# A change to a kernel

A Trainium2 kernel in raw Bass. Each change is traced through the code before it is run; then its result is given, and at the end why.

## The inputs

The reference program's inputs, by name, type and shape:

~~~text
L0_attn_x: float32 [2, 2048, 256]
L0_attn_Wq: float32 [256, 256]
L0_attn_bq: float32 [256]
L0_attn_Wk: float32 [256, 256]
L0_attn_bk: float32 [256]
L0_attn_Wv: float32 [256, 256]
L0_attn_bv: float32 [256]
L0_attn_Wo: float32 [256, 256]
L0_attn_bo: float32 [256]
L0_ffn_wqkv: float32 [2, 256, 1536]
L0_ffn_q_scale: float32 [2, 64]
L0_ffn_k_scale: float32 [2, 64]
L0_ffn_wo: float32 [2, 512, 256]
L0_ffn_ln_g: float32 [2, 256]
L0_ffn_ln_b: float32 [2, 256]
L0_ffn_w1: float32 [2, 256, 1364]
L0_ffn_b1: float32 [2, 1364]
L0_ffn_w2: float32 [2, 682, 256]
L0_ffn_b2: float32 [2, 256]
~~~

## The kernel

This version passes the check below. Parts that the changes do not touch are left out, as marked.

~~~python
from contextlib import ExitStack
import concourse.bass as bass
import numpy as np
from concourse import mybir
F32 = mybir.dt.float32
BF16 = mybir.dt.bfloat16
F32R = mybir.dt.float32r
ACT = mybir.ActivationFunctionType
ALU = mybir.AluOpType
AX = mybir.AxisListType
P = 128
B, T, C = 2, 2048, 256
NT = B * T // P
TB = T // P
# ... lines 15 to 28 left out
class Step:
# ... lines 30 to 36 left out
    def first(self, d):
# ... lines 38 to 48 left out
    def on(self, sem, per_step, when=lambda step: True):
# ... lines 50 to 55 left out
        for sem, per_step, when in self.sems.values():
# ... lines 57 to 60 left out
def walk(waiter, segments, tiles):
    t, skipped = segments[0][0], 0
    for first, steps, turns in segments:
        assert first == t + skipped
# ... lines 65 to 77 left out
def project_phase(nc, ins, x_sb, V1, qk_dram, ident, identb):
    with ExitStack() as ctx:
        sb = lambda n, s, d=F32: ctx.enter_context(nc.sbuf_tensor(n, s, d))
        ps = lambda n, s, d=F32: ctx.enter_context(nc.psum_tensor(n, s, d))
        sem = nc.alloc_semaphore
# ... lines 83 to 119 left out
        CHUNKS = (slice(0, 1), slice(1, 4), slice(4, TB), slice(TB, NT))
        FIRST_OF_CHUNK = {chunk.start: c for c, chunk in enumerate(CHUNKS)}
# ... lines 122 to 127 left out
        def _(sp):
            for c, here in enumerate(CHUNKS):
                b = here.start // TB
                sp.dma_start(x_sb[:, here], x_tiles[:, b, here.start - b * TB:here.stop - b * TB]).then_inc(x_loaded[c], 16)
            for g in range(NT // GROUP):
                b, tokens = g * GROUP // TB, slice(g * GROUP % TB * P, (g * GROUP % TB + GROUP) * P)
                sp.wait_ge(qkT_split, GROUP * (g + 1))
                for part, tile in enumerate((hiT, loT)):
                    for c in range(4):
                        heads = slice(b * H1 + c % 2 * (H1 // 2), b * H1 + (c % 2 + 1) * (H1 // 2))
# ... lines 138 to 187 left out
        def _(pool):
# ... lines 189 to 191 left out
            for t in steps:
# ... lines 193 to 198 left out
                if exists(t):
                    if t == 0:
                        pool.wait_ge(sin_loaded, 16)
                    pool.wait_ge(cos_done, t + 1)
                    v = qk[:, t % 2].rearrange("p (h s d) -> p h s d", s=2, d=HD)
                    o = qk_sin[:, t % 2].rearrange("p (h s d) -> p h s d", s=2, d=HD)
                    for half in range(2):
                        sn = sin_sb[:, t % TB, half, :].unsqueeze(1).to_broadcast([P, 2 * H1, HD])
                        last = nc.gpsimd.tensor_tensor(out=o[:, :, half], in0=v[:, :, 1 - half], in1=sn, op=ALU.mult)
                    last.then_inc(sin_done, 1)
        @block.tensor
        def _(pe):
            pe.wait_ge(ident_made, 3)
            pe.wait_ge(ones_made, 1)
            for t in steps:
                if exists(t + 1):
                    pe.wait_ge(xn_made, t + 2)
                    for k in range(NC):
                        last = nc.tensor.transpose(psT[:, (t + 1) % 2, k * P:(k + 1) * P], xn[:, (t + 1) % 4, k * P:(k + 1) * P], ident[:])
                    last.then_inc(xT_in_psum, 1)
                if exists(t):
                    s = t % 2
                    if t == 0:
                        pe.wait_ge(w_split, 1)
                    pe.wait_ge(xT_split, t + 1)
                    if t >= 2:
                        pe.wait_ge(cos_done, t - 1)
                        pe.wait_ge(v_copied, t - 1)
                    for out, columns, done in ((psQK[:, s], slice(0, 2 * C), None), (psV[:, s, 0:C], slice(2 * C, 3 * C), proj_done)):
                        for n, part in enumerate((bias_hi, bias_lo)):
                            nc.tensor.matmul(out, ones_row[0:1, :], part[0:1, columns], start=(n == 0), stop=False)
                        for k in range(NC):
                            for n, (x_part, w_part) in enumerate(((xT_hi, w_hi), (xT_hi, w_lo), (xT_lo, w_hi))):
                                last = nc.tensor.matmul(out, x_part[:, s, k * P:(k + 1) * P], w_part[:, k, columns],
                                                        start=False, stop=(k == NC - 1 and n == 2))
                    last.then_inc(proj_done, 1)
                if exists(t - 2):
                    v = t - 2
                    pe.wait_ge(rot_done, v + 1)
                    if v >= 2:
                        pe.wait_ge(qkT_split, v - 1)
                    for c in range(4):
                        last = nc.tensor.transpose(psR[:, v % 2, c * P:(c + 1) * P], qk_rot[:, v % 2, c * P:(c + 1) * P], ident[:])
                    last.then_inc(qkT_in_psum, 1)
        @block.scalar
        def _(act):
            act.dma_start(w_sb[:], ins["wqkv1"].rearrange("(k p) n -> p k n", p=P)).then_inc(weights_loaded, 16)
            act.dma_start(bias_sb[:], ins["bqkv1"].partition_broadcast(P)).then_inc(bias_loaded, 16)
            act.dma_start(cos_sb[:], ins["cos1"].rearrange("(t p) d -> p t d", p=P)).then_inc(cos_loaded, 16)
            act.dma_start(sin_sb[:], ins["sin1"].rearrange("(t p) (s d) -> p t s d", p=P, s=2)).then_inc(sin_loaded, 16)
            for t in steps:
                if exists(t + 1):
                    s = (t + 1) % 2
                    act.wait_ge(xT_in_psum, t + 2)
                    nc.scalar.copy(xT_hi[:, s], psT[:, s, 0:C]).then_inc(xT_rounded, 1)
                if exists(t + 2):
                    s = (t + 2) % 4
                    act.wait_ge(nmr_made, t + 3)
                    nc.scalar.activation(xn[:, s], x_sb[:, t + 2, :], ACT.Identity, bias=nmr[:, s:s + 1], scale=rstd[:, s:s + 1]).then_inc(xn_made, 1)
                if t == -2:
                    act.wait_ge(weights_loaded, 16)
                    nc.scalar.copy(w_hi[:], w_sb[:]).then_inc(w_rounded, 1)
                    act.wait_ge(bias_loaded, 16)
                    nc.scalar.copy(bias_hi[:], bias_sb[:]).then_inc(w_rounded, 1)
                if exists(t):
                    b, s = t // TB, t % 2
                    act.wait_ge(proj_done, t + 1)
                    if t >= 2:
                        act.wait_ge(sin_done, t - 1)
                    nc.scalar.copy(qk[:, s], psQK[:, s]).then_inc(qk_copied, 1)
                    nc.scalar.copy(V1[:, b * H1:(b + 1) * H1, t % TB, :], psV[:, s, 0:C].rearrange("p (h d) -> p h d", h=H1)).then_inc(v_copied, 1)
                if exists(t - 2):
                    v = t - 2
                    g, at = v // GROUP, v % GROUP
                    act.wait_ge(qkT_in_psum, v + 1)
                    if g >= 2 and at == 0:
                        act.wait_ge(stored[g % 2], 16 * STORES * (g // 2))
                    nc.scalar.copy(hiT[:, g % 2, :, at * P:(at + 1) * P], psR[:, v % 2].rearrange("p (c t) -> p c t", c=4)).then_inc(qkT_rounded, 1)
SPLIT_ROWS = 3 * D1
SCORE_ROWS = SPLIT_ROWS + 2
SECOND = P // 2
# ... lines 280 to 288 stand in the diff
ROWS_STEP, OUT_STEP = TB - 3, 3
def mask_and_shift(nc, pool, mask_sb, shift_sb):
    mask_made, shift_made = nc.alloc_semaphore("mask_made"), nc.alloc_semaphore("shift_made")
    nc.gpsimd.memset(shift_sb[:], 0.0).then_inc(shift_made, 1)
    pool.wait_ge(shift_made, 1)
    nc.gpsimd.affine_select(out=shift_sb[:, 0], in_=shift_sb[:, 0], compare_op=ALU.not_equal, fill=1.0,
                            base=1, pattern=[[-1, P]], channel_multiplier=1)
    nc.gpsimd.affine_select(out=shift_sb[:, 1], in_=shift_sb[:, 1], compare_op=ALU.not_equal, fill=1.0,
                            base=-(P - 1), pattern=[[-1, P]], channel_multiplier=1)
    nc.gpsimd.memset(mask_sb[:], 0.0).then_inc(mask_made, 1)
    pool.wait_ge(mask_made, 1)
    nc.gpsimd.affine_select(out=mask_sb[:, :, 0:P], in_=mask_sb[:, :, 0:P], compare_op=ALU.is_ge, fill=NO_KEY,
                            base=0, pattern=[[0, 2], [1, P]], channel_multiplier=-1)
    nc.gpsimd.affine_select(out=mask_sb[:, :, P:], in_=mask_sb[:, :, P:], compare_op=ALU.is_ge, fill=NO_KEY,
                            base=0, pattern=[[0, 2], [-1, P]], channel_multiplier=1)
def attention_phase(nc, qk_dram, rows_dram, QO, V1, mask_sb, shift_sb, ident):
    with ExitStack() as ctx:
        sb = lambda n, s, d=F32: ctx.enter_context(nc.sbuf_tensor(n, s, d))
        ps = lambda n, s, d=F32: ctx.enter_context(nc.psum_tensor(n, s, d))
        sem = nc.alloc_semaphore
        q_stack = sb("q_stack", [P, BODY, T], F32R)
        k_stack = sb("k_stack", [P, BODY, T], F32R)
        v_ones = sb("v_ones", [P, BODY, TB, VW])
        probs = sb("probs", [P, PROBS, 512])
        mx = sb("mx", [P, BODY, TB, 2])
        head_max = sb("head_max", [P, BODY, TB])
        m_parts = sb("m_parts", [P, P])
        m_rows = sb("m_rows", [2 * TB, P], F32R)
        o_stage = sb("o_stage", [P, 512])
        rsum = sb("rsum", [P, BODY, TB])
        scores = ps("scores", [P, BANKS1, 512])
        aux = ps("aux", [P, UNITS, 2, 512])
        pv = ps("pv", [P, 512])
        consts_made, minus_ones_made, pool_step = sem("consts_made"), sem("minus_ones_made"), sem("pool_step")
# ... lines 323 to 329 stand in the diff
        block = ctx.enter_context(nc.Block())
        def steps():
            return [(0, s) for s in range(LEAD, TB)] + [(1, s) for s in range(LEAD)]
        def max_item(d, s, j):
            a, local = divmod(BLOCKS * s + j + AHEAD, BLOCKS * TB)
            return d + a, local // BLOCKS, local % BLOCKS
        def aux_items(left):
            items = []
            for d, s in steps():
                for j in (0, 2):
                    a, tile, q = max_item(d, s, j)
                    if left >= a:
                        items.append((d, s, j, "max", (a, tile, q // 2)))
                if (d, s) == (0, ROWS_STEP) and left >= 1:
                    items.append((d, s, 3, "rows", 1))
                if (d, s) == (1, OUT_STEP):
                    items.append((d, s, 3, "out", 0))
            return items
        FIRST_ROWS = TB * 2 + 4
        PROLOGUE_ITEMS = (AHEAD + BLOCKS * LEAD) // 2 + 1
        assert len(aux_items(2)) % UNITS == 0 and PROLOGUE_ITEMS % UNITS == 0
        DVE_ITEMS = len(aux_items(2)) - 1
        def first_unit(left):
            return len(aux_items(1)) % UNITS if left == 0 else 0
        def all_heads(eng, head, per_head, per_slot=()):
            with eng.Fori(0, (NH - 2) // BODY) as m:
                for r in range(BODY):
                    head(r, m * BODY + r, 2)
                for semaphore, rises in per_head:
                    eng.sem_inc(semaphore, -BODY * rises)
                for semaphores, rises in per_slot:
                    for semaphore in semaphores:
                        eng.sem_inc(semaphore, -rises)
            head(0, NH - 2, 1)
            head(1, NH - 1, 0)
        @block.sync
        def _(sp):
            def load(slot, n, row0, loaded):
                for stack, what, parts in ((q_stack, 0, (0, 1, 0)), (k_stack, 1, (0, 0, 1))):
                    for i, part in enumerate(parts):
                        sp.dma_start(stack[row0 + i * D1:row0 + (i + 1) * D1, slot, :].bitcast(F32), qk_dram[what, part, n]).then_inc(loaded[slot], 16)
            def load_rows(r, slot, n):
                sp.wait_ge(rows_copied, r + 1)
                sp.dma_start(rows_dram[n].rearrange("a (t c) -> (a t) c", c=P), m_rows[:].bitcast(F32)).then_inc(rows_stored, 16)
                sp.wait_ge(rows_stored, 16 * (r + 1))
                sp.dma_start(q_stack[SPLIT_ROWS:SCORE_ROWS, slot, :].bitcast(F32), rows_dram[n]).then_inc(rows_loaded[slot], 16)
            def head(r, n, left):
                if left > 0:
                    sp.wait_ge(head_begun, r + 1)
                    load((r + 1) % BODY, n + 1, 0, for_scores_loaded)
                if left > 1:
                    load((r + 2) % BODY, n + 2, SECOND, for_max_loaded)
                if left > 0:
                    load_rows(r + 1, (r + 1) % BODY, n + 1)
            load(0, 0, SECOND, for_max_loaded)
            load(1, 1, SECOND, for_max_loaded)
            sp.wait_ge(minus_ones_made, 1)
            load(0, 0, 0, for_scores_loaded)
            load_rows(0, 0, 0)
            all_heads(sp, head, ((head_begun, 1), (rows_copied, 1), (rows_stored, 16)))
        @block.gpsimd
        def _(pool):
            nc.gpsimd.memset(k_stack[SECOND // 2:SECOND].bitcast(F32), -1.0).then_inc(minus_ones_made, 1)
            pool.wait_ge(minus_ones_made, 1)
            nc.gpsimd.memset(m_parts[:], 0.0).then_inc(consts_made, 1)
            nc.gpsimd.memset(v_ones[:], 0.0).then_inc(consts_made, 1)
            pool.wait_ge(consts_made, 2)
            nc.gpsimd.memset(v_ones[:, :, :, D1:D1 + 1], 1.0)
            def chain(instruction):
                instruction.then_inc(pool_step, 1)
                pool.wait_ge(pool_step, 1)
                pool.sem_inc(pool_step, -1)
            def split_max_and_v(r, slot, n):
                pool.wait_ge(maxima_taken, r + 1)
                chain(nc.gpsimd.tensor_copy(m_parts[:, 0:TB].bitcast(F32R), head_max[:, slot]))
                nc.gpsimd.tensor_tensor(out=m_parts[:, TB:2 * TB], in0=head_max[:, slot], in1=m_parts[:, 0:TB], op=ALU.subtract).then_inc(m_parts_made, 1)
                nc.gpsimd.tensor_copy(v_ones[:, slot, :, 0:D1], V1[:, n]).then_inc(v_made, 1)
            def head(r, n, left):
                if left > 0:
                    split_max_and_v(r + 1, (r + 1) % BODY, n + 1)
            split_max_and_v(0, 0, 0)
            all_heads(pool, head, ((maxima_taken, 1),))
            mask_and_shift(nc, pool, mask_sb, shift_sb)
        @block.tensor
        def _(pe):
            ring = dict(item=0, dve=0, act=0, last=[])
            def ring_unit():
                if len(ring["last"]) == UNITS:
                    pe.wait_ge(*ring["last"].pop(0))
                ring["item"] += 1
                return (ring["item"] - 1) % UNITS
            def for_dve():
                ring["dve"] += 1
                ring["last"].append((max_taken, ring["dve"]))
            def score_for_max(r, tile, block_of_keys, begun=None):
                if (tile, block_of_keys) == (0, 0):
                    pe.wait_ge(for_max_loaded[r % BODY], 16 * LOADS * (r // BODY + 1))
                if block_of_keys % 2 == 0:
                    ring["unit"] = ring_unit()
                rows = slice(SECOND, SECOND + SPLIT_ROWS)
                last = nc.tensor.matmul(aux[:, ring["unit"], block_of_keys % 2], q_stack[rows, r % BODY, tile * P:(tile + 1) * P],
                                        k_stack[rows, r % BODY, block_of_keys * 512:(block_of_keys + 1) * 512], start=True, stop=True)
                if block_of_keys % 2 == 1:
                    last.then_inc(max_in_psum, 1)
                    for_dve()
                elif begun is not None:
                    last.then_inc(begun, 1)
            def maximum_rows(r):
                pe.wait_ge(m_parts_made, r + 1)
                unit = ring_unit()
                nc.tensor.transpose(aux[:, unit, 0, 0:P], m_parts[:], ident[:]).then_inc(rows_in_psum, 1)
                ring["act"] += 1
                ring["last"].append((rows_freed, ring["act"]))
            def score(r, s, j):
                item = BLOCKS * (TB * r + s) + j
                if item >= BANKS1:
                    pe.wait_ge(probs_ready, item - BANKS1 + 1)
                if (s, j) == (0, 0):
                    pe.wait_ge(for_scores_loaded[r % BODY], 16 * LOADS * (r // BODY + 1))
# ... lines 449 to 466 stand in the diff
                last.then_inc(max_in_psum, 1)
                for_dve()
            def step(r, d, s, left, first=False):
                for j in range(BLOCKS):
                    if left >= d:
                        score(r + d, s, j)
# ... lines 473 to 482 stand in the diff
                        output_item(r)
            def head(r, n, left):
                if r == 0:
                    ring.update(start, last=list(start["last"]))
                for d, s in steps():
                    step(r, d, s, left)
            for m in range(AHEAD):
                score_for_max(m // (BLOCKS * TB), m // BLOCKS % TB, m % BLOCKS)
                if m == 2 * FIRST_ROWS - 1:
                    maximum_rows(0)
            for s in range(LEAD):
# ... lines 494 to 500 stand in the diff
            def copy_rows(r, unit):
                act.wait_ge(rows_in_psum, r + 1)
                nc.scalar.copy(m_rows[:], aux[0:2 * TB, unit, 0, 0:P]).then_inc(rows_copied, 1)
                act.drain().then_inc(rows_freed, 1)
# ... lines 505 to 519 stand in the diff
                        if left >= d:
                            exponentiate(r + d, s, j)
            copy_rows(0, FIRST_ROWS % UNITS)
# ... lines 523 to 529 stand in the diff
            def next_item():
                taken[0] += 1
                dve.wait_ge(max_in_psum, taken[0])
            def take_max(slot, tile, half, unit):
                next_item()
                nc.vector.reduce_max(mx[:, slot, tile, half:half + 1], aux[:, unit].rearrange("p a k -> p (a k)"), AX.X).then_inc(max_taken, 1)
                if (tile, half) == (TB - 1, 1):
                    dve.drain().then_inc(maxima_written, 1)
                    dve.wait_ge(maxima_written, 1)
                    dve.sem_inc(maxima_written, -1)
                    nc.vector.tensor_tensor(head_max[:, slot], mx[:, slot, :, 0], mx[:, slot, :, 1], ALU.max).then_inc(maxima_taken, 1)
            def write_output(r, n, unit):
                next_item()
                item = aux[:, unit, 0].rearrange("p (c j d) -> p c j d", c=4, j=4)
                nc.vector.reciprocal(rsum[:, r].rearrange("p (c j) -> p c j", c=4), item[:, :, :, D1]).then_inc(rsum_made, 1)
                dve.wait_ge(rsum_made, 1)
                dve.sem_inc(rsum_made, -1)
                nc.vector.tensor_tensor(QO[:, n].rearrange("p (j c) d -> p c j d", j=4), item[:, :, :, 0:D1],
                                        rsum[:, r].rearrange("p (c j) -> p c j", c=4).unsqueeze(3).to_broadcast([P, 4, 4, D1]),
                                        ALU.mult).then_inc(max_taken, 1)
            def head(r, n, left):
                if r == 0:
                    taken[0] = start
                for at, (d, s, j, kind, what) in enumerate(aux_items(left)):
                    unit = (first_unit(left) + at) % UNITS
                    if kind == "max":
                        take_max((r + what[0]) % BODY, what[1], what[2], unit)
                    if kind == "out":
                        write_output(r, n, unit)
            units = [("max", u) for u in range((AHEAD + BLOCKS * LEAD) // 2)]
            units.insert(FIRST_ROWS, ("rows", 0))
            for at, (kind, u) in enumerate(units):
                if kind == "max":
                    take_max(u // (2 * TB), u // 2 % TB, u % 2, at % UNITS)
            start = taken[0]
            all_heads(dve, head, ((max_in_psum, DVE_ITEMS),))
OUT_SEGMENTS = ((-2, 7, 0), (5, UNROLL, 6), (29, 8, 0))
def output_phase(nc, ins, x_sb, QO, ident, x1_dram, load_weights):
    with ExitStack() as ctx:
        sb = lambda n, s, d=F32: ctx.enter_context(nc.sbuf_tensor(n, s, d))
        ps = lambda n, s, d=F32: ctx.enter_context(nc.psum_tensor(n, s, d))
        sem = nc.alloc_semaphore
        w_sb = sb("wo1_sb", [P, NC, C])
        bias_sb = sb("bo1_sb", [P, C])
        x1_sb = sb("x1_made_sb", [P, B, TB, C])
        o_tile = sb("o_tile", [P, 4, C])
        oT = sb("oT2", [P, 4, C])
        y_normed = sb("y_normed", [P, 4, C])
        stats = sb("stats2", [P, 2, 4, 6])
        mv = sb("mv2", [P, 2, 4, 2])
        var_eps = sb("var_eps2", [P, 2, 4])
        minus_half = sb("minus_half2", [P, 1])
        rstd = sb("rstd2", [P, 2, 4])
        nmr = sb("nmr2", [P, 2, 4])
        psT = ps("psT2", [P, 4, 512])
        psY = ps("psY2", [P, 4, 512])
        weights_loaded, x1_stored = sem("wo1_loaded"), sem("x1_stored")
        o_made, oT_in_psum, oT_copied, y_done = sem("o2_made"), sem("oT2_in_psum"), sem("oT2_copied"), sem("y2_done")
        half_made, y_normed_made, x1_written, x1_normed = sem("half2_made"), sem("y2_normed_made"), sem("x1_written"), sem("x1_normed")
        stats_made, mv_made, var_made, rstd_made, nmr_made = ([sem(f"{x}2{j}_made") for j in range(2)] for x in ("stats", "mv", "var", "rstd", "nmr"))
        STORES = (0, 6, 11, 14, TB)
        x1_out = x1_dram.rearrange("p (b t) c -> p b t c", b=B)
        block = ctx.enter_context(nc.Block())
        @block.sync
        def _(sp):
            sp.dma_start(w_sb[:], ins["wo1"].rearrange("(k p) n -> p k n", p=P)).then_inc(weights_loaded, 16)
            sp.dma_start(bias_sb[:], ins["bo1"].partition_broadcast(P)).then_inc(weights_loaded, 16)
            load_weights(sp)
            for start, end in zip(STORES, STORES[1:]):
                sp.wait_ge(x1_normed, B * end)
                sp.dma_start(x1_out[:, :, start:end], x1_sb[:, :, start:end]).then_inc(x1_stored, 16)
            sp.wait_ge(x1_stored, 16 * (len(STORES) - 1))
        @block.gpsimd
        def _(pool):
            w = Waiter(pool)
            w.on(mv_made[0], 1), w.on(mv_made[1], 1), w.on(var_made[0], 1), w.on(var_made[1], 1)
            nc.gpsimd.memset(minus_half[:], -0.5).then_inc(half_made, 1)
            pool.wait_ge(half_made, 1)
            for st in walk(w, OUT_SEGMENTS, NT):
                for j, d in ((0, 0), (1, -3)):
# ... lines 610 to 635 left out
        def _(act):
# ... lines 637 to 640 left out
            for st in walk(w, OUT_SEGMENTS, NT):
                if st.exists(1):
                    w.upto(oT_in_psum, st.t + 2)
                    nc.scalar.copy(oT[:, st.slot(1)], psT[:, st.slot(1), 0:C]).then_inc(oT_copied, 1)
                if st.exists(2):
                    b = (st.t + 2) % 2
                    nc.scalar.copy(o_tile[:, st.slot(2)].rearrange("p (h d) -> p h d", d=D1),
# ... lines 648 to 689 left out
INNER = H2 * D2
# ... lines 691 to 698 left out
PLACE = {h: (j, u) for j, pair in enumerate(PAIRS) for u, h in enumerate(pair)}
# ... lines 700 to 715 left out
def nth_last(step, d):
    before = sum((turns - 1) * steps for first, steps, turns in SEGMENTS if turns and first < NT)
    return step.t + before + d - (LAYERS - 1) * NT
def item_counts():
    ready, freed, n = {}, {}, {"ready": {"act": 0, "dve": 0}, "freed": {"act": 0, "dve": 0}}
    t, skipped = SEGMENTS[0][0], 0
    for first, steps, turns in SEGMENTS:
# ... lines 723 to 736 left out
class Weights:
    def __init__(self, nc, ctx):
        sb = lambda n, s, d=F32: ctx.enter_context(nc.sbuf_tensor(n, s, d))
        sem = nc.alloc_semaphore
# ... lines 741 to 755 left out
    def x1_places(self, free_space):
        places, at = [], 0
        spaces = [t[:, 0].rearrange("p k n -> p (k n)") for t in (self.w1, self.w2, self.wo)] + [free_space]
        for space, loaded in zip(spaces, self.x1_loaded):
            n = min(space.shape[1] // C, NT - at)
            places.append((slice(at, at + n), space[:, 0:n * C].rearrange("p (t c) -> p t c", c=C), loaded))
# ... lines 762 to 778 left out
def feed_forward_phase(nc, weights, x_sb, free_space, x1_dram, x1_places, mask_sb, shift_sb, ident, identb):
    with ExitStack() as ctx:
        sb = lambda n, s, d=F32: ctx.enter_context(nc.sbuf_tensor(n, s, d))
        sem = nc.alloc_semaphore
# ... lines 783 to 815 left out
        probs = after_split[0](4, 2, 2 * P)
# ... lines 817 to 835 left out
        ps = [ctx.enter_context(nc.psum_tensor(f"bank{b}", [P, 512], F32)) for b in range(BANKS)]
        bank = lambda name: ps[BANK_OF[name]]
# ... lines 838 to 841 left out
        zero_made, half_made, qscale_made = (sem(f"{x}3_made") for x in ("zero", "half", "qscale"))
# ... lines 843 to 854 left out
        def _(sp):
            sp.wait_ge(first_layer_done, 1)
            for tiles, place, loaded in x1_places[:-1]:
                sp.dma_start(place, x1_dram[:, tiles]).then_inc(loaded, 16)
# ... lines 859 to 897 left out
        def _(pe):
# ... lines 899 to 913 left out
            for st in walk(w, SEGMENTS, LAYERS * NT):
# ... lines 915 to 923 left out
                if st.exists(1):
                    w.upto(rotary_done, t + 2)
                    for a, name in enumerate(("qT", "kT")):
# ... lines 927 to 930 left out
                if st.exists(-1):
                    read("Y", t - 1)
                    out = begin("shift", t - 1)
                    last = nc.tensor.matmul(out[:, 0:P], shift_sb[:, 0], x_mid[:, st.slot(-1), P:C], start=True, stop=st.first(-1))
                    if not st.first(-1):
                        last = nc.tensor.matmul(out[:, 0:P], shift_sb[:, 1], x_mid[:, st.slot(-3), P:C], start=False, stop=True)
                    end(last, "shift")
                if st.exists(0):
                    for j in range(4):
                        read(f"S{j}", t)
                        out = begin(f"PT{j}", t)
                        for u in range(2):
                            for kb in range(1 if st.first(0) else 0, 2):
                                last = nc.tensor.transpose(out[:, (2 * u + kb) * P:(2 * u + kb + 1) * P], probs[:, j, u, kb * P:(kb + 1) * P], ident[:])
                        end(last, f"PT{j}")
                if st.exists(2):
# ... lines 947 to 950 left out
                    for a, name in enumerate(("q", "k", "v")):
# ... lines 952 to 954 left out
                        for k in range(NC):
                            for n, (x_part, w_part) in enumerate(((xT_hi, wqkv_hi), (xT_hi, wqkv_lo), (xT_lo, wqkv_hi))):
# ... lines 957 to 965 left out
                if st.exists(0):
# ... lines 967 to 969 left out
                    for c in range(4):
                        for kb in range(1 if st.first(0) else 0, 2):
                            for half in range(2):
                                j, u = PLACE[2 * c + half]
                                last = nc.tensor.matmul(out[half * D2:(half + 1) * D2, c * P:(c + 1) * P],
                                                        v_sb[:, st.slot(0 if kb else -2), (2 * c + half) * D2:(2 * c + half + 1) * D2], PT[:, j, u, kb],
                                                        start=(kb == 0 or st.first(0)), stop=(kb == 1), tile_position=(0, half * D2))
                    end(last, "oT")
                if st.exists(-1):
                    read("hT", t - 1)
                    for j in range(3):
                        out = begin(f"H{j}", t - 1)
                        for i, chunk in enumerate((2 * j, 2 * j + 1, HW + 2 * j, HW + 2 * j + 1) if j < 2 else (HW - 1, 2 * HW, 2 * HW - 1)):
# ... lines 983 to 986 left out
                if st.exists(1):
                    read("qT", t + 1)
                    read("kT", t + 1)
                    for j in range(4):
                        out = begin(f"S{j}", t + 1)
                        nc.tensor.matmul(out[:], identb[:], mask_sb[:].rearrange("p a k -> p (a k)"), start=True, stop=False, skip_group_check=True)
                        for u, h in enumerate(PAIRS[j]):
                            rows = slice(h % 2 * D2, (h % 2 + 1) * D2)
                            for kb in range(1 if st.first(1) else 0, 2):
                                last = nc.tensor.matmul(out[:, (2 * u + kb) * P:(2 * u + kb + 1) * P], qT[rows, h // 2, :],
                                                        kT[rows, st.slot(1 if kb else -1), h // 2, :], start=False, stop=(u == 1 and kb == 1), skip_group_check=True)
# ... lines 998 to 1004 left out
                if st.exists(-1):
# ... lines 1006 to 1008 left out
                    for c in range(HC):
                        rows = slice(0, P if c < HW else HR)
# ... lines 1011 to 1013 left out
        def _(act):
# ... lines 1015 to 1019 left out
            def item(name, v):
                w.upto(for_act, ready[name, v])
                return bank(name)
            def round_wqkv(layer):
                act.wait_ge(loaded_pe[layer], 16 * 4)
                for a in range(3):
                    columns = slice(a * INNER, (a + 1) * INNER)
                    nc.scalar.copy(wqkv_hi[:, layer, :, columns], wqkv_sb[:, layer, :, columns]).then_inc(wqkv_rounded, 1)
            for st in walk(w, SEGMENTS, LAYERS * NT):
# ... lines 1029 to 1031 left out
                if st.exists(2):
                    src = item("xT", t + 2)
                    s = st.slot(2, 2)
                    nc.scalar.copy(xT_hi[:, s, P:P + 1], zero_col[:] if st.first(2) else carry_hi[:, st.slot(0)])
                    nc.scalar.copy(xT_hi[:, s, 0:P], src[:, 0:P])
                    nc.scalar.copy(carry_hi[:, st.slot(2)], src[:, C - 1:C])
                    nc.scalar.copy(xT_hi[:, s, P + 1:], src[:, P:C - 1]).then_inc(xT_rounded, 1)
                if st.exists(1):
                    src = item("qT", t + 1)
                    nc.scalar.copy(qT[:].rearrange("p c t -> p (c t)"), src[:]).then_inc(by_act, 1)
                    src = item("kT", t + 1)
                    nc.scalar.copy(kT[:, st.slot(1)].rearrange("p c t -> p (c t)"), src[:]).then_inc(by_act, 1)
                if st.exists(0):
                    for j in (0, 2):
                        src = item(f"PT{j}", t).rearrange("p (u b q) -> p u b q", u=2, b=2)
                        b0 = 1 if st.first(0) else 0
                        nc.scalar.copy(PT[:, j, :, b0:], src[:, :, b0:]).then_inc(by_act, 1)
                if st.exists(2):
                    for a, name in enumerate(("q", "k")):
                        src = item(name, t + 2)
                        nc.scalar.activation(squares[:, a], src[:], ACT.Square).then_inc(squares_made, 1)
                if st.exists(-1):
                    src = item("hT", t - 1)
# ... lines 1055 to 1058 left out
                if st.exists(0):
                    src = item("oT", t)
                    nc.scalar.copy(oT[:].rearrange("p c t -> p (c t)"), src[:]).then_inc(by_act, 1)
                if st.exists(2):
                    src = item("v", t + 2)
                    nc.scalar.copy(v_sb[:, st.slot(2)], src[:]).then_inc(by_act, 1)
# ... lines 1065 to 1070 left out
                if st.exists(-1):
                    for j in range(3):
                        src = item(f"H{j}", t - 1)
# ... lines 1074 to 1081 left out
                if st.exists(1):
                    for j in range(4):
                        w.upto(max_made, 4 * (t + 1) + j + 1)
                        src = bank(f"S{j}")
                        b0 = P if st.first(1) else 0
                        for u, h in enumerate(PAIRS[j]):
                            last = nc.scalar.activation(probs[:, j, u, b0:], src[:, u * 2 * P + b0:(u + 1) * 2 * P], ACT.Exp,
# ... lines 1089 to 1091 left out
        def _(dve):
# ... lines 1093 to 1102 left out
            def item(name, v):
# ... lines 1104 to 1106 left out
            def split_wqkv(layer):
                for a in range(3):
                    dve.wait_ge(wqkv_rounded, 3 * layer + a + 1)
                    columns = slice(a * INNER, (a + 1) * INNER)
                    nc.vector.tensor_tensor(wqkv_lo[:, layer, :, columns], wqkv_sb[:, layer, :, columns],
                                            wqkv_hi[:, layer, :, columns], ALU.subtract).then_inc(wqkv_split, 1)
            def hidden(st, j):
                t = st.t
                w.upto(gate_made, 3 * (t - 1) + j + 1)
                for i in range(2):
                    chunk = 2 * j + i
                    rows, column = (slice(0, P), chunk) if chunk < HW else (slice(0, HR), 2 * HW)
# ... lines 1119 to 1121 left out
            for st in walk(w, SEGMENTS, LAYERS * NT):
# ... lines 1123 to 1125 left out
                if st.exists(2):
                    w.upto(xT_rounded, t + 3)
                    src, s = item("xT", t + 2), st.slot(2, 2)
                    nc.vector.tensor_copy(xT_lo[:, s, P:P + 1], zero_col[:] if st.first(2) else carry_lo[:, st.slot(0)])
# ... lines 1130 to 1132 left out
                if st.exists(-1):
                    mid, up = x_mid[:, st.slot(-1)], item("shift", t - 1)
# ... lines 1135 to 1151 left out
                if st.exists(0):
                    for j in (1, 3):
                        src = item(f"PT{j}", t).rearrange("p (u b q) -> p u b q", u=2, b=2)
                        b0 = 1 if st.first(0) else 0
# ... lines 1156 to 1160 left out
                if st.exists(2):
                    for a, name in enumerate(("q", "k")):
# ... lines 1163 to 1166 left out
                if st.exists(2):
# ... lines 1168 to 1172 left out
                    for half, op in ((0, ALU.subtract), (1, ALU.add)):
                        of_half = lambda a: a.rearrange("p a (h s d) -> p a h s d", s=2, d=D2 // 2)[:, :, :, half]
# ... lines 1175 to 1181 left out
                for j in range(4):
                    if st.exists(1):
                        src = item(f"S{j}", t + 1).rearrange("p (u k) -> p u k", u=2)
                        nc.vector.tensor_reduce(negmax[:, j], src[:, :, P if st.first(1) else 0:], AX.X, ALU.max, negate=True).then_inc(max_made, 1)
# ... lines 1186 to 1190 left out
                for j in range(4):
                    if st.exists(1):
# ... lines 1193 to 1195 left out
                        p4 = probs[:, j, :, P if st.first(1) else 0:]
                        nc.vector.tensor_tensor(p4, p4, rsums[:, j].unsqueeze(2).to_broadcast([P, 2, P if st.first(1) else 2 * P]), ALU.mult).then_inc(by_dve, 1)
                    if j == 1 and st.exists(0):
                        src = item("Y", t)
                        nc.vector.tensor_tensor(x_mid[:, st.slot(0)], src[:, 0:C], x_sb[:, st.tile(0), :], ALU.add).then_inc(by_dve, 1)
                if st.exists(-1):
                    src = item("F", t - 1)
                    w.upto(x_b2_made, t)
                    nc.vector.tensor_tensor(x_sb[:, st.tile(-1), :], src[:, 0:C], x_sb[:, st.tile(-1), :], ALU.add).then_inc(by_dve, 1)
def final_phase(nc, x_sb, x1_dram, x1_places, out):
    sem = nc.alloc_semaphore
# ... lines 1207 to 1210 left out
    for n, (tiles, place, loaded) in enumerate(x1_places):
        for at in range(tiles.start, tiles.stop, STEP):
            end = min(at + STEP, tiles.stop)
            pieces.append((slice(at, end), place[:, at - tiles.start:end - tiles.start], loaded, n in (1, 2)))
    by_dve, by_pool = ([p for p in pieces if p[3] == late] for late in (False, True))
    with ExitStack() as ctx:
        block = ctx.enter_context(nc.Block())
        @block.sync
        def _(sp):
            tiles, place, loaded = x1_places[-1]
            sp.dma_start(place, x1_dram[:, tiles]).then_inc(loaded, 16)
# ... lines 1222 to 1229 left out
        def _(pool):
            for here, place, loaded, _ in by_pool:
                pool.wait_ge(loaded, 16)
                nc.gpsimd.tensor_tensor(out=x_sb[:, here], in0=x_sb[:, here], in1=place, op=ALU.add).then_inc(sum_made_pool, 1)
        @block.vector
        def _(dve):
            for here, place, loaded, _ in by_dve:
                dve.wait_ge(loaded, 16)
                nc.vector.tensor_tensor(x_sb[:, here], x_sb[:, here], place, ALU.add).then_inc(sum_made_dve, 1)
# ... lines 1239 to 1261 left out
def kernel(**inputs):
# ... lines 1263 to 1270 left out
    half = np.arange(0, D2, 2, dtype=f32)
    inv2 = (f32(1.0) / f32(10000.0) ** (half / f32(D2))).astype(f32)
    fr2 = pos[:, None] * inv2[None, :]
    base = (half + f32(0.4 * D2)) / f32(1.4 * D2)
# ... lines 1275 to 1314 left out
~~~

## The check

Each version is built for the chip and then run in the instruction-level simulator with its race detector on. The run must end, and the outputs must be finite and agree with the reference within bounds. A version can fail by a data race, a semaphore race, a deadlock, NaN or inf, wrong values, a read of memory that it has not written, or a refusal by the build. The simulator fills memory that was never written with NaN and refuses most reads of bytes that still belong to an earlier tile. The race detector takes semaphore waits and drains, with what follows from them, as order. Queue order serves between TensorE's matmuls and transposes, except in the row-tile case below; on another engine it does not order a compute instruction's write after an earlier compute instruction's read, whatever the distance. It also counts as data races, when nothing orders them, two engines on one PSUM bank and 32-partition quadrant, reads included; two matmuls from different row tiles of one tiling mode into one bank and quadrant; and two Pool instructions in which different Q7 cores both read or both write the same 16 partitions, the cores being counted from each operand's start partition. A wait on an engine's compute instruction covers its earlier compute instructions. Most reads of SBUF or PSUM bytes last written under another tensor's name are refused, padding included.

## Change 1, to the kernel above

~~~diff
--- before.py
+++ after.py
@@ -280,9 +280,10 @@
 BLOCKS = T // 512
 BANKS1 = 3
 UNITS = 2
-PROBS = 8
+PROBS = 3 * BLOCKS
 BODY = 3
 VW = 32
+HALF = 256
 LEAD = 5
 AHEAD = BLOCKS * (TB + LEAD) - 1
 LOADS = 6
@@ -323,7 +324,9 @@
         for_max_loaded, for_scores_loaded, rows_loaded = ([sem(f"{name}_loaded{slot}") for slot in range(BODY)] for name in ("for_max", "for_scores", "rows"))
         head_begun, rows_copied, rows_freed, rows_stored = (sem(n) for n in ("head_begun", "rows_copied", "rows_freed", "rows_stored"))
         scores_ready, probs_ready = sem("scores_ready"), sem("probs_ready")
-        pv_done, pv_copied, v_made = sem("pv_done"), sem("pv_copied"), sem("v_made")
+        pv_done = [sem(f"pv_half{half}_done") for half in range(2)]
+        pv_copied = [sem(f"pv_half{half}_copied") for half in range(2)]
+        v_made = sem("v_made")
         max_in_psum, max_taken, maxima_taken, maxima_written = sem("max_in_psum"), sem("max_taken"), sem("maxima_taken"), sem("maxima_written")
         m_parts_made, rows_in_psum = sem("m_parts_made"), sem("rows_in_psum")
         rsum_made = sem("rsum_made")
@@ -449,18 +452,26 @@
                     pe.wait_ge(rows_loaded[r % BODY], 16 * (r // BODY + 1))
                 nc.tensor.matmul(scores[:, item % BANKS1], k_stack[0:SCORE_ROWS, r % BODY, s * P:(s + 1) * P],
                                  q_stack[0:SCORE_ROWS, r % BODY, j * 512:(j + 1) * 512], start=True, stop=True).then_inc(scores_ready, 1)
-            def weigh(r, s):
+            def weigh(r, s, half):
                 if s == 0:
                     pe.wait_ge(v_made, r + 1)
                     if r:
-                        pe.wait_ge(pv_copied, r)
+                        pe.wait_ge(pv_copied[half], r)
                 pe.wait_ge(probs_ready, BLOCKS * (TB * r + s + 1))
+                columns = slice(half * HALF, (half + 1) * HALF)
                 for j in range(BLOCKS):
-                    last = nc.tensor.matmul(pv[VW * j:VW * (j + 1), :], v_ones[:, r % BODY, s, :], probs[:, (BLOCKS * s + j) % PROBS],
-                                            start=(s == 0), stop=(s == TB - 1), tile_position=(0, VW * j))
-                last.then_inc(pv_done, 1)
+                    last = nc.tensor.matmul(pv[VW * j:VW * (j + 1), columns], v_ones[:, r % BODY, s, :], probs[:, (BLOCKS * (TB * r + s) + j) % PROBS, columns],
+                                            start=(s == 0 and half == 0), stop=(s == TB - 1 and half == 1), skip_group_check=True, tile_position=(0, VW * j))
+                last.then_inc(pv_done[half], 1)
+            def weigh_earlier(r, d, s, back, half, left, first):
+                if s >= back:
+                    if left >= d:
+                        weigh(r + d, s - back, half)
+                elif not first:
+                    weigh(r + d - 1, TB + s - back, half)
             def output_item(r):
-                pe.wait_ge(pv_copied, r + 1)
+                pe.wait_ge(pv_copied[0], r + 1)
+                pe.wait_ge(pv_copied[1], r + 1)
                 unit = ring_unit()
                 for c in range(4):
                     last = nc.tensor.transpose(aux[:, unit, 0, c * P:(c + 1) * P], o_stage[:, c * P:(c + 1) * P], ident[:])
@@ -473,10 +484,10 @@
                     a, tile, block_of_keys = max_item(d, s, j)
                     if left >= a:
                         score_for_max(r + a, tile, block_of_keys, head_begun if (d, s, j) == (0, LEAD, 1) else None)
-                    if j == 2 and s == 0 and not first:
-                        weigh(r + d - 1, TB - 1)
-                    elif j == 2 and s and left >= d:
-                        weigh(r + d, s - 1)
+                    if j == 0:
+                        weigh_earlier(r, d, s, 2, 1, left, first)
+                    if j == 2:
+                        weigh_earlier(r, d, s, 1, 0, left, first)
                     if j == 2 and (d, s) == (0, ROWS_STEP) and left >= 1:
                         maximum_rows(r + 1)
                     if j == 2 and (d, s) == (1, OUT_STEP) and not first:
@@ -494,7 +505,7 @@
                 step(-1, 1, s, 2, first=True)
             assert ring["item"] == PROLOGUE_ITEMS + 1
             start = dict(ring, last=list(ring["last"]))
-            all_heads(pe, head, ((m_parts_made, 1), (v_made, 1), (pv_copied, 1), (probs_ready, BLOCKS * TB), (max_taken, DVE_ITEMS), (rows_freed, 1)),
+            all_heads(pe, head, ((m_parts_made, 1), (v_made, 1), (pv_copied[0], 1), (pv_copied[1], 1), (probs_ready, BLOCKS * TB), (max_taken, DVE_ITEMS), (rows_freed, 1)),
                       ((for_max_loaded, 16 * LOADS), (for_scores_loaded, 16 * LOADS), (rows_loaded, 16)))
         @block.scalar
         def _(act):
@@ -505,15 +516,16 @@
             def exponentiate(r, s, j):
                 item = BLOCKS * (TB * r + s) + j
                 act.wait_ge(scores_ready, item + 1)
-                if j == 0 and TB * r + s >= 2:
-                    act.wait_ge(pv_done, TB * r + s - 1)
+                if j == 0 and item >= PROBS:
+                    act.wait_ge(pv_done[1], TB * r + s - PROBS // BLOCKS + 1)
                 nc.scalar.activation(probs[:, item % PROBS], scores[:, item % BANKS1], ACT.Exp, scale=float(D1) ** -0.5).then_inc(probs_ready, 1)
             def head(r, n, left):
                 for d, s in steps():
-                    if (d, s) == (1, 1):
-                        act.wait_ge(pv_done, TB * (r + 1))
-                        nc.scalar.copy(o_stage[:], pv[:]).then_inc(pv_copied, 1)
                     for j in range(BLOCKS):
+                        for half, place in enumerate(((1, 1, 0), (1, 1, 3))):
+                            if (d, s, j) == place:
+                                act.wait_ge(pv_done[half], TB * (r + 1))
+                                nc.scalar.copy(o_stage[:, half * HALF:(half + 1) * HALF], pv[:, half * HALF:(half + 1) * HALF]).then_inc(pv_copied[half], 1)
                         if (d, s, j) == (0, ROWS_STEP, 3) and left >= 1:
                             place = [what[3] for what in aux_items(left)].index("rows")
                             copy_rows(r + 1, (first_unit(left) + place) % UNITS)
@@ -523,7 +535,7 @@
             for s in range(LEAD):
                 for j in range(BLOCKS):
                     exponentiate(0, s, j)
-            all_heads(act, head, ((rows_in_psum, 1), (scores_ready, BLOCKS * TB), (pv_done, TB)))
+            all_heads(act, head, ((rows_in_psum, 1), (scores_ready, BLOCKS * TB), (pv_done[0], TB), (pv_done[1], TB)))
         @block.vector
         def _(dve):
             taken = [0]
~~~

### Trace

1. The hunks, in order.
 - Constants: `PROBS` goes from 8 to `3 * BLOCKS` = 12 (T = 2048, so BLOCKS = 4); `HALF = 256` is new. Touches `probs`, [P, 12, 512] F32.
 - Semaphores: `pv_done` and `pv_copied` become lists of two; `v_made` stays single.
 - `weigh(r, s, half)`: writes 256 columns of `pv`, with a new `probs` index, new start/stop flags and `skip_group_check`. `weigh_earlier` is new. `output_item` waits on both `pv_copied` semaphores.
 - `step`: half 1 of two steps back at j == 0, half 0 of one step back at j == 2.
 - PE resets: both `pv_copied` semaphores.
 - ACT: the `probs` reuse wait moves to `pv_done[1]`; the `pv` copy is split between places (1, 1, 0) and (1, 1, 3).
 - ACT resets: both `pv_done` semaphores.

2. Space. `probs` grows from 16 to 24 KiB per partition. In `attention_phase`, the stacks are 24 KiB each, `v_ones` 6 KiB and `o_stage` 2 KiB, so this phase holds about 82 KiB with the small tiles. Sizes from outer scopes are partly left out, so the total cannot be formed. Nothing printed shows it near 208 KiB.

3. Does the `probs` slot agree between writer and reader? ACT writes `probs[:, item % PROBS]` with item = 4(16r+s)+j. PE reads `(BLOCKS * (TB * r + s) + j) % PROBS`, the same number. A body trip covers 3·64 = 192 items, and 192 mod 12 = 0, so r = 3 before the reset and r = 0 after it give the same slot. This closes.

4. Is a slot overwritten while half 1 still needs it? At step s, j = 0, ACT waits for `pv_done[1]` ≥ 16r+s−2, which is the completion of half 1 of step s−3, the slot's previous user. In the prologue, item 12 is s = 3 and waits for 1, which is `weigh(0, 0, 1)`. PE issues half 0 of a step before half 1, and the Trainium skill says matmuls complete in program order, so half 0 is covered. In the prologue, `weigh(0, 0, 1)` is issued at step 2, j = 0, before the score of step 3. No cycle arises here.

5. Do the accumulation flags work over the shared bank? `pv` is [P, 512] F32, 2 KiB per partition: exactly one bank. Tile position (0, 32j) puts each j in its own quadrant. `start` is true only for s = 0, half 0. On PE the order around a head change is: step 0, j = 0: half 1 of s = 14; step 0, j = 2: half 0 of s = 15; step 1, j = 0: half 1 of s = 15; step 1, j = 2: half 0 of s = 0 for the next head, with `start`. The Trainium skill's PSUM page says the start clears the bits of the whole bank in the written quadrants, not the data. All of the old head's half 1 has been issued by then, so no partial sum loses its bits. At step 2, j = 0, half 1 of s = 0 finds its bits clear and overwrites. The sums are right; the old data of half 1 survives until then.

6. Can the copies deadlock? Copy 0 waits for `pv_done[0]` ≥ 16(r+1), met by the matmuls at step 0, j = 2. Copy 1 waits for `pv_done[1]` ≥ 16(r+1), met by step 1, j = 0. PE waits for copy 0 at step 1, j = 2 and for copy 1 at step 2, j = 0. Copy 1 stands after the exponentials of step 1, j = 0 to 2, whose scores PE has issued by j = 2, before its half 0 `weigh`; and that `weigh` needs only copy 0. Thus no cycle. With left = 0 the copies and the last `weigh` calls still run, since `s >= back` fails for s = 0 and 1 as needed.

7. Are the copies safe against PE's writes to the other half? Copy 0 reads `pv[:, 0:256]` on ACT, all four quadrants. The neighbour on PE is `weigh(r, 15, 1)` at (1, 1, 0), writing columns 256:512 of the same bank and quadrants. The bytes are disjoint, but the rule counts by bank and quadrant. Question: does anything order the two?
 - Copy 0 after the matmuls: it waits on `pv_done[0]`, last raised at step 0, j = 2. The latest score wait ACT has passed is that of step 0, j = 3. Its last `pv_done[1]` wait, at step 0, is 16(r+1)−2, half 1 of s = 13. None covers half 1 of s = 15.
 - The matmuls after copy 0: `weigh(r, 15, 1)` has s = 15, so it skips the `pv_copied` wait. It waits for `probs_ready` ≥ 64(r+1), the exponentials of step 15. The score just before it, item 64(r+1)+4, waits for `probs_ready` ≥ 64(r+1)+2, the exponentials of step 0, j = 0 and 1. Copy 0 stands on ACT after step 0, j = 3, so neither covers it.
 - The ring waits on PE at step 1 are for `max_taken` raised by DVE; `rows_freed` belongs to `ROWS_STEP` = 13, before copy 0 on ACT. Neither implies copy 0.
 Nothing orders them. For r = 0 in the first body trip the values are: copy waits `pv_done[0]` ≥ 16, matmul waits `probs_ready` ≥ 64 and the score 66.

8. The second pair. Copy 1 at (1, 1, 3) reads `pv[:, 256:512]`. PE at (1, 1, 2) runs `weigh(r+1, 0, 0)` on columns 0:256. It waits for `pv_copied[0]` ≥ r+1 and `probs_ready` ≥ 64(r+1)+4, the exponentials of step 0. Copy 1 comes after the exponentials of step 1, j = 2, so it is not covered; copy 1 waits only for `weigh(r, 15, 1)`, which precedes. ACT's latest score wait, step 1, j = 2, is signalled before this `weigh`. Again unordered. The next half 1 matmuls at step 2 do wait for copy 1.

9. Are the resets consistent? ACT takes 3·16 off each `pv_done`, PE 3 off each `pv_copied`, per trip of three heads. In the trip, each half is raised 48 times and copied 3 times. PE has waited for both copies at `OUT_STEP` = 3 of the third head before it subtracts. `o_stage`'s two halves are both waited for by `output_item`. These close.

10. Ranking. Space, slots, flags, waits and resets hold on the printed lines. What does not hold is the bank: the PSUM page of the Trainium skill says an ACT read and a TensorE write on one bank and quadrant at once collide even at disjoint columns. The pair of step 7 comes first, at the first head change, and step 8 follows in the same step. No wait orders either, so the detector should report a PSUM conflict on `pv` whatever the timing of the values.

Verdict before the run: it fails with a data race (chance of passing: 4 in 100).

### Result

The version failed with a data race.

~~~text
PsumBankConflict: PSUM bank conflict (core 0): Activation READ(pv) and the earlier PE WRITE(pv) both use PSUM bank 7, partitions 0-31, and nothing orders them: the earlier instruction is PE instruction #1052 and engine Activation is only synchronized with PE instructions through #1048.
Prior Instruction I-2919 :  PE Matmult wait:S[probs_ready]>=64 out=[dt.float32@pv_set+256:[[512, 32], [1, 256]]] in=[dt.float32@probs_set+256:[[6144, 128], [1, 256]], dt.float32@v_ones_set+480:[[1536, 128], [1, 32]]] start_tensor_calc=False stop_tensor_calc=True tile_size=(128, 32) tile_position=(0, 0) 
Current Instruction I-4567 : ACT TensorCopy wait:S[pv_half0_done]>=16 out=[dt.float32@o_stage_set:[[512, 128], [1, 256]]] in=[dt.float32@pv_set:[[512, 128], [1, 256]]]  update:S[pv_half0_copied]++1
~~~

## Trying a fix

Step 7 found this pair: ACT I-4567 is copy 0, waiting for `pv_half0_done` >= 16; PE I-2919, #1052, is `weigh(0, 15, 1)`, beyond #1048. Step 8's pair is the same slip. All eight banks are taken, so PE must wait for each copy before its next `pv` write.

~~~diff
--- before.py
+++ after.py
@@ -457,6 +457,8 @@
                     pe.wait_ge(v_made, r + 1)
                     if r:
-                        pe.wait_ge(pv_copied[half], r)
+                        pe.wait_ge(pv_copied[1], r)
                 pe.wait_ge(probs_ready, BLOCKS * (TB * r + s + 1))
+                if s == TB - 1 and half == 1:
+                    pe.wait_ge(pv_copied[0], r + 1)
                 columns = slice(half * HALF, (half + 1) * HALF)
                 for j in range(BLOCKS):
~~~

Half 1 of the last step now follows copy 0, and the next head's first half 0 follows copy 1, which covers copy 0. Deadlock is the new risk, but copy 0 needs only step 0's work, and copy 1 only scores through (1, 1, 2), which PE issues before waiting. The counts and resets stay. A hidden fault could be copy 0's read before any `stop`, though it is synchronised; that weighs less. Chance of passing: 83 in 100.

The patched version passed the check.

The run confirms that both waits together close the conflicts without deadlock; it tested neither edit alone, and the patched version was not run on a chip. The patch cures the fault and keeps the split, but gives up overlapping a half's copy with the other half's matmuls. The forecast's "copy 1 only scores through (1, 1, 2)" is false: copy 1 also waits for `pv_done[1]` ≥ 16(r+1), raised by `weigh(r, 15, 1)`.

## Why change 1 failed

PSUM is guarded by bank and 32-partition quadrant, not by column: so say the check and the Trainium skill's PSUM page. Before the change, one whole-bank copy waited for every matmul of its head, and the next head's first matmuls waited for that copy.

A chip would be harmed whenever the accesses overlap: the skill measures `PSUM_COLLISION` and wrong read data for a ScalarE read against a TensorE write, disjoint columns included. This kernel on a chip: not run.

The trace in hindsight. The forecast before the first run was right. Step 7 decided it, and it holds; so does step 8.

The failing run settles that step 7's pair is reported. It does not show step 8's pair, which follows from the code; the patched version orders both pairs at once, so no run isolates the second. What step 6 says of the waits, that the `weigh` at step 1, j = 2 "needs only copy 0", fits the failing version; in the patched version it needs copy 1 too. Step 2 formed no total, because some sizes stand in left-out lines; the patched version was built and passed.

To carry over. When an accumulator's evacuation is split into column halves with separate semaphores, check whether both halves share a PSUM bank and quadrant; if so, each copy must be ordered against the matmuls of the other half as well.
